# A change to a kernel

A Trainium2 kernel in raw Bass for eight cores. Each change is traced through the code before it is run; then its result is given, and at the end why.

## The inputs

From the reference program:

~~~python
kernel_name = 'mk_cond_seq_d4_seqx_r4_36b2bd'
~~~

The reference program's inputs, by name, type and shape, before any split over the cores:

~~~text
x: float32 [64, 64, 256]
cond_256: float32 [64, 64]
L0_cond_norm_w: float32 [256, 64]
L0_cond_up_w: float32 [2048, 256]
L0_cond_down_w: float32 [256, 1024]
L1_cond_attn_gamma_w: float32 [256, 64]
L1_cond_attn_beta_w: float32 [256, 64]
L1_cond_W_q: float32 [256, 256]
L1_cond_W_k: float32 [256, 256]
L1_cond_W_v: float32 [256, 256]
L1_cond_W_o: float32 [256, 256]
L1_cond_attn_alpha_w: float32 [256, 64]
L1_cond_ffn_gamma_w: float32 [256, 64]
L1_cond_ffn_beta_w: float32 [256, 64]
L1_cond_gate_w: float32 [1024, 256]
L1_cond_hidden_w: float32 [1024, 256]
L1_cond_out_w: float32 [256, 1024]
L1_cond_out_b: float32 [256]
L1_cond_ffn_alpha_w: float32 [256, 64]
L2_cond_weight: float32 [256]
L2_cond_bias: float32 [256]
L2_cond_lin_w: float32 [256, 64]
L2_cond_lin_b: float32 [256]
L3_cond_Wd: float32 [128, 256]
L3_cond_bd: float32 [128]
L3_cond_Wu: float32 [256, 128]
L3_cond_bu: float32 [256]
L3_cond_Wdd: float32 [32768, 64]
L3_cond_bdd: float32 [32768]
L3_cond_Wdu: float32 [32768, 64]
L3_cond_bdu: float32 [32768]
~~~

## The kernel

This version passes the check below. Parts that the changes do not touch are left out, as marked.

~~~python
from contextlib import ExitStack
import numpy as np
import concourse.bass as bass
from concourse import mybir
F32 = mybir.dt.float32
F32R = mybir.dt.float32r
BF16 = mybir.dt.bfloat16
I32 = mybir.dt.int32
ALU = mybir.AluOpType
ACT = mybir.ActivationFunctionType
P = 128
CORES = 8
BATCH, L, D = 64, 64, 256
C = 64
FF = 1024
BN = 128
HEAD = 16
NB = BATCH // CORES
TOK = NB * L
DC = D // P
FC = FF // P
TILES = TOK // P
BLOCKS = 2
BT = TOK // BLOCKS
BS = NB // BLOCKS
QUARTERS = 4
QW = FF // QUARTERS
HYPER = BN * D
PIECE = 2048
CHUNKS = HYPER // PIECE
PAIRS = NB // 2
MAGIC = 1.5 * 2.0 ** 23
RSQRT_SEED = float(0x5F3759DF)
SCORE_SCALE = (HEAD / D) ** 0.5
# ... lines 35 to 44 stand in the diff
def three_pass(tensor, out, stationary, moving, start, stop):
    (s_hi, s_lo), (m_hi, m_lo) = stationary, moving
    tensor.matmul(out, s_hi, m_hi, start=start, stop=False)
    tensor.matmul(out, s_hi, m_lo, start=False, stop=False)
    return tensor.matmul(out, s_lo, m_hi, start=False, stop=stop)
HYPER_AT_A, HYPER_AT_B, HYPER_AT_C = {1: (0,), 2: (1, 2), 3: (3, 4)}, {2: 7, 3: 8, 4: 9, 5: 10, 6: 11, 7: 12}, {1: 15}
QUERY, KEY, VALUE = range(3)
def build(nc, x, cond_t, cond_w, vectors, masks, w_up, w_down, w_attn, w_ffn, w_hyper, w_base, out):
    adapter = nc.dram_tensor("adapter_weights", (2 * NB, HYPER), F32, kind="Internal").ap()
    x_tiles = x.rearrange("(i p) d -> p i d", p=P)
    out_tiles = out.rearrange("(i p) d -> p i d", p=P)
    with ExitStack() as whole:
        def sem(name):
            return whole.enter_context(nc.semaphore(name))
        def sbuf(name, shape, dtype=F32, stack=whole):
            return stack.enter_context(nc.sbuf_tensor(name, shape, dtype))
        def bank(name):
            return whole.enter_context(nc.psum_tensor(name, [P, 512], F32))
        def shared(pad, *alternatives):
            made = []
            for tensors in alternatives:
                with ExitStack() as s:
                    made.append([sbuf(*t, stack=s) for t in tensors])
            def room(shape, dtype):
                return -(-int(np.prod(shape[1:])) * (2 if dtype == BF16 else 4) // 32) * 32
            sbuf(pad, [P, max(sum(room(*t[1:]) for t in tensors) for tensors in alternatives) // 4])
            return made
# ... lines 72 to 74 left out
        ones_bd = sbuf("ones_bd", [P, 32])
        warm = sbuf("warm", [P, 2])
        cond2 = sbuf("cond2", [P, 32])
# ... lines 78 to 84 stand in the diff
        rstd = sbuf("rstd", [P, TILES])
        newton = sbuf("newton", [P, 3, TILES])
# ... lines 87 to 94 stand in the diff
        y_t = sbuf("y_t", [P, DC, BT])
# ... lines 96 to 111 stand in the diff
            [("ones", [P, P], F32), ("ident_bf", [P, P], BF16),
             ("cond_in", [C, NB], F32), *((n, [P, TILES], F32) for n in ("absmax", "q_step", "q_inv", "y_scale")),
             *((n, [P, 1], F32) for n in ("abs_sum", "w_scale", "w_rec")), ("condw_in", [C, 8 * D], F32), ("ct_rows", [P, 512], F32), ("gelu", [P, 3, QW], F32), ("prod", [P, 2, FF], F32), ("rounded", [P, FF], F32),
             ("quant", [P, 2, FF], BF16), ("q_t", [P, 2, FC, P], BF16), ("wd_q", [P, FC, D], BF16),
# ... lines 116 to 135 stand in the diff
        bank_t = bank("bank_t")
        bank_h = bank("bank_h")
        bank_g = bank("bank_g")
# ... lines 139 to 143 left out
        s_ps = [bank_u0, bank_s]
        d_out = [[bank_o, bank_u0], [bank_p, bank_s]]
        def proj_bank(g, which):
            return (bank_g, bank_u1)[(3 * g + (KEY, QUERY, VALUE).index(which)) % 2]
        ct_ps = bank_s[:, :].rearrange("p (w c j b) -> p w j c b", w=2, c=DC, j=4)[:, :, :, :, 0:NB]
        ct0_ps = bank_p[:, 0:DC * NB].rearrange("p (c b) -> p c b", c=DC)
# ... lines 150 to 169 stand in the diff
        a_up_done, gelu_done, prod_done, absmax_done, small_done, round_done, quant_done = (
            sem("a_" + n) for n in ("up_done", "gelu_done", "prod_done", "absmax_done", "small_done", "round_done", "quant_done"))
        y_scale_made = sem("a_y_scale_made")
        q_turned, qt_made, a_down_done, a_resid_done = sem("q_turned"), sem("qt_made"), sem("a_down_done"), sem("a_resid_done")
        hy_done, hy_made = sem("hy_done"), sem("hy_made")
# ... lines 175 to 188 stand in the diff
        c_yt_made, c_y_turned, c_resid_done = sem("c_yt_made"), sem("c_y_turned"), sem("c_resid_done")
        wd_ld, wu_ld = ([sem(f"{w}_ld{g}") for g in range(BLOCKS)] for w in ("wd", "wu"))
        c_used = sem("c_used")
        wd_made, wu_made, stats_done, stat_step = sem("wd_made"), sem("wu_made"), sem("stats_done"), sem("stat_step")
        d_xn_made, d_turned, d_xt_made, d_xb_made, d_down_done, d_relu_done, d_out_done, d_res_made, stored = (
            sem("d_" + n) for n in ("xn_made", "turned", "xt_made", "xb_made", "down_done", "relu_done", "out_done", "res_made", "stored"))
        def slot_of(piece):
            return ring[:, piece % SLOTS]
        def loaded(piece):
            return ring_ld[piece % SLOTS], 16 * (piece // SLOTS + (piece % SLOTS >= DOWN))
        def norm_index(stage, g):
            return 2 * "BC".index(stage) + g
        with nc.Block() as block:
            @block.sync
            def _(sp):
                def load(piece, source):
                    sp.dma_start(slot_of(piece), source).then_inc(ring_ld[piece % SLOTS], 16)
                def store_chunks(i):
                    sp.wait_ge(hy_made, 2 * i + 2)
                    for j in range(4):
                        rows = adapter[:, 2 * i * PIECE:(2 * i + 2) * PIECE].rearrange("r (k j n) -> r k j n", k=2, j=4)
                        sp.dma_start(rows[:, :, j], hy_out[32 * j:32 * j + 2 * NB, i % 2]).then_inc(hy_st[i % 2], 16)
                def place_values(g):
                    if g == 0:
                        sp.wait_ge(v_zero, 1)
                    sp.wait_ge(v_made, g + 1)
                    for p in range(2):
                        for j in range(2):
                            sp.dma_start(v_bd[j * L:(j + 1) * L, g * BS + p:(g + 1) * BS:2, j].rearrange("p i a b -> p i (a b)"),
                                         v_raw[p * L:(p + 1) * L, :, j * P:(j + 1) * P]).then_inc(v_ld[g], 16)
# ... lines 219 to 225 stand in the diff
                        sp.wait_ge(up_lo_pool, 2)
# ... lines 227 to 234 stand in the diff
                        sp.wait_ge(hy_done, HYPER_PIECE.index(before) + 1)
                    load(piece, w_hyper[k])
                def load_ffn(i):
                    sp.wait_ge(hy_done, HYPER_PIECE.index(FFN_PIECE[i] - SLOTS) + 1)
# ... lines 239 to 250 left out
                for part in range(2):
                    sp.dma_start(cond2[part * C:(part + 1) * C, part * NB:(part + 1) * NB], cond_t).then_inc(cond2_ld, 16)
# ... lines 253 to 255 left out
                load(DOWN, w_down)
# ... lines 257 to 263 stand in the diff
                for k in range(2, 5):
# ... lines 265 to 291 left out
                for g in range(BLOCKS):
                    for part, (w, ld) in enumerate(((wd, wd_ld), (wu, wu_ld))):
                        rows = adapter[part * NB + g * BS:part * NB + (g + 1) * BS].rearrange("b (p f) -> p b f", p=P)
# ... lines 295 to 300 left out
            def _(pool):
# ... lines 302 to 306 left out
                pool.memset(ones[:, :], 1.0).then_inc(ones_made, 1)
                pool.memset(ones_bd[:, :], 0.0).then_inc(bd_ones_made, 1)
                for j in range(2):
                    pool.wait_ge(bd_ones_made, j + 1)
                    pool.memset(ones_bd[j * L:(j + 1) * L, j * HEAD:(j + 1) * HEAD], 1.0).then_inc(bd_ones_made, 1)
# ... lines 312 to 320 stand in the diff
                                       wa_hi[:, q].rearrange("p c f -> p (c f)").bitcast(F32), ALU.subtract).then_inc(up_lo_pool, 1)
                def split_a(t):
                    pool.wait_ge(a_hi_made, t + 1)
# ... lines 324 to 359 stand in the diff
                    pool.tensor_tensor(act_lo[:, m], act_f[:, m % 2], act_hi[:, m].bitcast(F32), ALU.subtract).then_inc(act_lo_made, 1)
                def whole_weights(g, part, half):
                    w, ld, made = ((wd, wd_ld, wd_made), (wu, wu_ld, wu_made))[part]
                    seqs = slice(g * BS + 2 * half, g * BS + 2 * half + 2)
                    pool.wait_ge(ld[g], 16)
# ... lines 365 to 372 stand in the diff
                    if m < 6:
# ... lines 374 to 377 left out
            def _(act):
# ... lines 379 to 396 left out
                def quants_out(t):
                    act.wait_ge(q_turned, t + 1)
                    wait(act, a_down_done, t - 1)
                    act.activation(q_t[:, t % 2], turned_q.rearrange("p (b c) -> p b c", c=P), ACT.Identity).then_inc(qt_made, 1)
                def hyper_out(k):
# ... lines 402 to 411 stand in the diff
                        act.wait_ge(step_done, BASE_STEPS)
# ... lines 413 to 423 stand in the diff
                up_high(0)
# ... lines 425 to 435 left out
                act.wait_ge(*loaded(DOWN))
                act.activation(wd_q[:, :, :].rearrange("p a b -> p (a b)"), slot_of(DOWN), ACT.Abs,
                               accum_out=abs_sum[:, :]).then_inc(abs_made, 1)
                act.wait_ge(ct_rows_done, 1)
# ... lines 440 to 447 stand in the diff
                        act.wait_ge(ct_done, 1)
# ... lines 449 to 451 left out
                    quants_out(t - 1)
# ... lines 453 to 460 stand in the diff
                    gelu_of(t, 3)
                    if t == 2:
                        act.wait_ge(a_resid_done, 2)
# ... lines 464 to 486 stand in the diff
                        act.wait_ge(v_ld[g - 1], 4 * 16)
                    act.activation(v_raw[:, :, :].rearrange("p a b -> p (a b)"), proj_bank(g, VALUE)[:, :], ACT.Identity).then_inc(v_made, 1)
                def exponent(b):
                    act.wait_ge(shift_done, b + 1)
                    act.activation(prob[:, b % 2], prob[:, b % 2], ACT.Exp).then_inc(exp_done, 1)
                def turned_out(b):
# ... lines 493 to 509 stand in the diff
                act.wait_ge(a_resid_done, 3)
# ... lines 511 to 523 stand in the diff
                        squares(3, sq_made)
# ... lines 525 to 530 left out
                    if b == 2:
                        ffn_high(1, 1)
# ... lines 533 to 548 stand in the diff
                    act.wait_ge(c_up_done, M + 1)
                    wait(act, c_prod_done, M - 1)
                    act.activation(silu[:, m % 2], c_u[m % 2][:, 0:BT], ACT.Silu).then_inc(silu_done, 1)
# ... lines 552 to 563 left out
                def relu(T):
                    g, i = divmod(T, 2)
                    tok = slice(i * P, (i + 1) * P)
                    act.wait_ge(d_down_done, T + 1)
                    act.activation(down[:, g, tok], d_low[i][:, 0:P], ACT.Relu, bias=b_down).then_inc(d_relu_done, 1)
                def results_out(T):
                    g, i = divmod(T, 2)
                    act.wait_ge(d_out_done, T + 1)
                    act.activation(result[:, T], d_out[g][i][:, 0:D], ACT.Copy).then_inc(d_res_made, 1)
# ... lines 573 to 589 stand in the diff
                        relu(T)
# ... lines 591 to 593 left out
            def _(dve):
# ... lines 595 to 672 left out
                def normalise(g):
                    for t in (2 * g, 2 * g + 1):
                        dve.tensor_scalar(xn[:, t], X[:, t], rstd[:, t:t + 1], None, ALU.mult).then_inc(n_xn_made, 1)
                def condition(stage, g):
# ... lines 677 to 692 stand in the diff
                    dve.tensor_tensor_reduce(out=xn[:, 2 * g + 1], in0=X[:, 2 * g + 1], in1=X[:, 2 * g + 1], scale=1.0, scalar=0.0,
                                             op0=ALU.mult, op1=ALU.add, accum_out=sumsq[:, 2 * g + 1:2 * g + 2]).then_inc(sq_dve, 1)
# ... lines 695 to 720 left out
                for t in range(TILES):
# ... lines 722 to 752 left out
                    if t == 3:
                        condition("B", 0)
                    if t == 0:
# ... lines 756 to 784 stand in the diff
                    dve.wait_ge(score_done, b + 1)
                    dve.tensor_reduce(row_max, scores, mybir.AxisListType.X, ALU.max).then_inc(max_done, 1)
                    dve.wait_ge(max_done, b + 1)
                    wait(dve, p_turned, b - 1)
                    dve.tensor_tensor(prob[:, b % 2].rearrange("p (a l) -> p a l", l=L), scores,
                                      row_max.unsqueeze(2).to_broadcast([P, 8, L]), ALU.subtract).then_inc(shift_done, 1)
                def attend(p):
# ... lines 792 to 799 stand in the diff
                    wait(dve, b_y_turned, g)
                    dve.tensor_tensor(y_t[:, :, :].rearrange("p c (b l) -> p c b l", l=L),
                                      bank_g[:, :].rearrange("p (c b l) -> p c b l", c=DC, l=L),
# ... lines 803 to 808 left out
                def last_squares(g):
                    t = 2 * g + 1
                    dve.wait_ge(b_resid_done, g + 1)
                    dve.tensor_tensor_reduce(out=xn[:, t], in0=X[:, t], in1=X[:, t], scale=1.0, scalar=0.0,
                                             op0=ALU.mult, op1=ALU.add, accum_out=sumsq[:, t:t + 1]).then_inc(sq_last, 1)
                def block_seed(g):
                    tiles = slice(2 * g, 2 * g + 2)
# ... lines 816 to 831 stand in the diff
                        dve.wait_ge(base_ld, 16)
                        for i in range(2):
                            step(dve.scalar_tensor_tensor(out=base[:, i], in0=base_in[:, 2 * i + 1], scalar=0.1,
                                                          in1=base_in[:, 2 * i], op0=ALU.mult, op1=ALU.add))
                        assert steps[0] == BASE_STEPS
                    if b == 1:
# ... lines 838 to 845 stand in the diff
                        attend((b - 3) // 2)
# ... lines 847 to 849 left out
                for i in range(3):
# ... lines 851 to 857 stand in the diff
                    dve.wait_ge(silu_done, M + 1)
                    wait(dve, act_hi_made, M - 1)
                    wait(dve, act_lo_made, M - 1)
                    dve.tensor_tensor(act_f[:, m % 2], c_u[m % 2][:, BT:2 * BT], silu[:, m % 2], ALU.mult).then_inc(c_prod_done, 1)
# ... lines 862 to 899 left out
                for m in range(FC):
# ... lines 901 to 910 left out
                    if m == 5:
                        rsqrt_step(second)
                        rsqrt_step(second, last=True)
# ... lines 914 to 920 stand in the diff
                        c_scale(0)
# ... lines 922 to 947 left out
            def _(pe):
# ... lines 949 to 1010 left out
                def turn_back():
                    for i in range(2):
                        for c in range(DC):
                            ins = pe.transpose(bank_t[:, i * D + c * P:i * D + (c + 1) * P], y_t[:, c, i * P:(i + 1) * P], ident[:, :])
                    return ins
# ... lines 1016 to 1024 stand in the diff
                    if g == 0:
                        pe.wait_ge(a_h_made, TILES)
                    else:
# ... lines 1028 to 1041 stand in the diff
                        pe.wait_ge(prod_done, QUARTERS * (TILES - 1) + 2)
                    else:
# ... lines 1044 to 1071 stand in the diff
                    wait(pe, pt_made, b)
                    if b == 0:
                        pe.wait_ge(qt_made, TILES)
# ... lines 1075 to 1077 left out
                def attend(b):
# ... lines 1079 to 1090 left out
                    for half in range(2):
                        for pair in range(2):
                            rows = slice(32 * (2 * half + pair), 32 * (2 * half + pair + 1))
                            pe.matmul(o_ps[b // 2 % 2][rows, 1, :, b % 2], ones_bd[:, :], turned[:, :, pair, half * L:(half + 1) * L],
                                      start=True, stop=True)
                    for c in range(DC):
                        for half in range(2):
                            for pair in range(2):
                                rows = slice(32 * (2 * half + pair), 32 * (2 * half + pair + 1))
                                ins = pe.matmul(o_ps[b // 2 % 2][rows, 0, c, b % 2],
                                                v_bd[:, b, :, :, c * 4 + half * 2 + pair].rearrange("p a b -> p (a b)"),
# ... lines 1102 to 1118 stand in the diff
                    if g == 0:
                        pe.wait_ge(n_hg_made, BLOCKS)
                    else:
                        pe.wait_ge(n_hg_made, BLOCKS + 1)
                    turn_back().then_inc(b_y_turned, 1)
                def c_turn(g):
                    pe.wait_ge(n_xn_made, 2 * (norm_index("C", g) + 1))
                    pe.wait_ge(b_resid_done, g + 1)
                    turn_block(g).then_inc(n_turned, 1)
                def c_up(g, m):
# ... lines 1129 to 1137 stand in the diff
                    if M == 1:
                        pe.wait_ge(pt_made, NB)
                    wait(pe, c_prod_done, M - 1)
# ... lines 1141 to 1177 left out
                def d_down(T):
# ... lines 1179 to 1187 left out
                    for s in range(2):
                        tok, here = slice((2 * i + s) * L, (2 * i + s + 1) * L), slice(s * L, (s + 1) * L)
                        for c in range(DC):
                            for half in range(2):
                                cols = slice(c * BN + half * 64, c * BN + (half + 1) * 64)
# ... lines 1193 to 1195 left out
                def d_up(T):
# ... lines 1197 to 1205 left out
                    for c in range(DC + 1):
                        for s in range(2):
                            rows, tok = slice(s * L, (s + 1) * L), slice((2 * i + s) * L, (2 * i + s + 1) * L)
# ... lines 1209 to 1314 left out
def kernel(**inputs):
# ... lines 1316 to 1323 left out
    vectors = np.concatenate([i["L1_cond_out_b"].reshape(DC, P), i["L2_cond_weight"].reshape(DC, P),
# ... lines 1325 to 1331 stand in the diff
    w_attn = np.stack([chunked(w) for w in (wq, wk, wv, i["L1_cond_W_o"].T)], 1).reshape(P, -1)
    w_ffn = np.stack([chunked(i[f"L1_cond_{a}_w"].T).reshape(P, PIECE) for a in ("gate", "hidden", "out")])
    w_hyper = np.concatenate([i["L3_cond_Wdd"].reshape(BN, DC, P, C).transpose(3, 2, 1, 0).reshape(C, HYPER),
# ... lines 1335 to 1338 left out
    shared = {
# ... lines 1340 to 1342 left out
    shared = {k: np.ascontiguousarray(a) for k, a in shared.items()}
    in_maps = []
    for core in range(CORES):
# ... lines 1346 to 1353 left out
    result = run_bass_kernel_spmd(nc, in_maps, core_ids=list(range(CORES)))
    return np.concatenate([result.results[core]["out"].reshape(NB, L, D) for core in range(CORES)])
~~~

## The check

Each version is built for the chip and then run in the instruction-level simulator with its race detector on. The run must end, and the outputs must be finite and agree with the reference within bounds. A version can fail by a data race, a semaphore race, a deadlock, NaN or inf, wrong values, a read of memory that it has not written, or a refusal by the build. The simulator fills memory that was never written with NaN and refuses most reads of bytes that still belong to an earlier tile.

## Change 1, to the kernel above

~~~diff
--- before.py
+++ after.py
@@ -35,10 +35,10 @@
 C_NORM, C_AG, C_AB, C_AA, C_FG, C_FB, C_FA, C_LIN = range(8)
 CT_STEPS, BASE_STEPS = 6, 8
 SLOTS = 4
-UP_01, UP_23, DOWN, ATTN = range(4)
+UP_01, UP_23, DOWN = range(3)
 FFN_AFTER = 7
-HYPER_PIECE = [4 + k + (3 if k >= FFN_AFTER else 0) for k in range(CHUNKS)]
-FFN_PIECE = [4 + FFN_AFTER + i for i in range(3)]
+HYPER_PIECE = [3 + k + (3 if k >= FFN_AFTER else 0) for k in range(CHUNKS)]
+FFN_PIECE = [3 + FFN_AFTER + i for i in range(3)]
 def wait(eng, sem, value):
     if value > 0:
         eng.wait_ge(sem, value)
@@ -78,7 +78,7 @@
         vec = sbuf("vec", [P, 11])
         out_b, l2_w, l2_b, lin_b, b_up = (vec[:, 2 * i:2 * i + 2] for i in range(5))
         b_down = vec[:, 10:11]
-        mask = sbuf("mask", [P, 2])
+        mask = sbuf("mask", [P, 6])
         CT = sbuf("CT", [P, 8, DC, NB])
         l2_w2 = sbuf("l2_w2", [P, DC])
         sumsq = sbuf("sumsq", [P, TILES])
@@ -87,8 +87,8 @@
         stats = sbuf("stats", [P, TILES, 6])
         moments = sbuf("moments", [P, TILES, 2])
         base = sbuf("base", [P, 2, D])
-        wb_hi = sbuf("wb_hi", [P, 4, DC, D], F32R)
-        wb_lo = sbuf("wb_lo", [P, 4, DC, D], F32R)
+        wb = sbuf("wb", [P, 4, DC, D])
+        hb = [sbuf(f"hb{g}", [P, DC, BT]) for g in range(BLOCKS)]
         h = sbuf("h", [P, DC, BT])
         h_hi = [sbuf(f"h_hi{g}", [P, DC, BT], F32R) for g in range(BLOCKS)]
         h_lo = [sbuf(f"h_lo{g}", [P, DC, BT], F32R) for g in range(BLOCKS)]
@@ -96,16 +96,14 @@
         v_bd = sbuf("v_bd", [P, NB, 2, HEAD, 8])
         hy_out = sbuf("hy_out", [P, 2, 2, 512])
         recip = sbuf("recip", [P, DC, P])
-        o_norm = sbuf("o_norm", [P, DC, P])
         s_max = sbuf("s_max", [P, 2, 8])
         (ring,), (wd, wu) = shared(
             "ring_pad", [("ring", [P, SLOTS, PIECE], F32)], [("wd", [P, NB, D], F32), ("wu", [P, NB, D], F32)])
-        (wa_hi, wa_lo), (km1_hi, km1_lo, q1_hi, q1_lo, o0_hi, o0_lo, o1_hi, o1_lo) = shared(
+        (wa_hi, wa_lo), (km1, q1, o0, o1) = shared(
             "up_pad",
             [(n, [P, QUARTERS, DC, 2 * QW], F32R) for n in ("wa_hi", "wa_lo")],
-            [(n, [P, 4, DC * BS, L], F32R) for n in ("km1_hi", "km1_lo")]
-            + [(n, [P, DC * BS, 2, L], F32R) for n in ("q1_hi", "q1_lo")]
-            + [(n, [P, DC, BT], F32R) for n in ("o0_hi", "o0_lo", "o1_hi", "o1_lo")])
+            [("km1", [P, 4, DC * BS, L], F32), ("q1", [P, DC * BS, 2, L], F32)]
+            + [(n, [P, DC, BT], F32) for n in ("o0", "o1")])
         (ones, ident_bf, cond_in, absmax, q_step, q_inv, y_scale, abs_sum, w_scale, w_rec,
           condw_in, ct_rows, gelu, prod, rounded, quant, q_t, wd_q, base_in, a_h, a_hi, a_lo), (wc_hi, wc_lo) = shared(
             "ffn_pad",
@@ -116,20 +114,17 @@
              ("base_in", [P, 4, D], F32), ("a_h", [P, 2, DC, P], F32), ("a_hi", [P, 2, DC, P], F32R),
              ("a_lo", [P, 2, DC, P], F32R)],
             [("wc_hi", [P, 3, PIECE], F32R), ("wc_lo", [P, 3, PIECE], F32R)])
-        (km0_hi, km0_lo), (act_hi, act_lo) = shared(
-            "km_pad", [(n, [P, 4, DC * BS, L], F32R) for n in ("km0_hi", "km0_lo")],
+        (km0,), (act_hi, act_lo) = shared(
+            "km_pad", [("km0", [P, 4, DC * BS, L], F32)],
             [(n, [P, FC, BT], F32R) for n in ("act_hi", "act_lo")])
-        (q0_hi, q0_lo, k_hi, k_lo, prob, prob_t, v_raw), (silu, act_f, x_t, x_b, result, down) = shared(
+        (q0, prob, prob_t, v_raw), (silu, act_f, x_t, x_b, result, down) = shared(
             "attn_pad",
-            [(n, [P, DC * BS, 2, L], F32R) for n in ("q0_hi", "q0_lo")]
-            + [(n, [P, DC * BS, L], F32R) for n in ("k_hi", "k_lo")]
+            [("q0", [P, DC * BS, 2, L], F32)]
             + [(n, [P, 2, 512], F32) for n in ("prob", "prob_t")] + [("v_raw", [P, 2, D], F32)],
             [(n, [P, 2, BT], F32) for n in ("silu", "act_f")]
             + [(n, [P, 2, DC, BT], F32) for n in ("x_t", "x_b")]
             + [("result", [P, TILES, D], F32), ("down", [P, 2, BT], F32)])
-        km = [(km0_hi, km0_lo), (km1_hi, km1_lo)]
-        q_parts = [(q0_hi, q0_lo), (q1_hi, q1_lo)]
-        o_parts = [(o0_hi, o0_lo), (o1_hi, o1_lo)]
+        km, q_half, attended = [km0, km1], [q0, q1], [o0, o1]
         bank_u0, bank_u1 = bank("bank_u0"), bank("bank_u1")
         bank_o = bank("bank_o")
         bank_p = bank("bank_p")
@@ -150,20 +145,19 @@
         ya_ps = bank_s[:, 0:D]
         turned_q = bank_p[:, :].bitcast(BF16)
         o_ps = [bank[:, :].rearrange("p (w c s l) -> p w c s l", w=2, c=DC, s=2) for bank in (bank_o, bank_u1)]
-        cond_in_ld, condw_ld, cond2_ld, vec_ld, base_ld = (
-            sem(n) for n in ("cond_in_ld", "condw_ld", "cond2_ld", "vec_ld", "base_ld"))
+        cond_in_ld, condw_ld, cond2_ld, vec_ld, base_ld, wb_ld = (
+            sem(n) for n in ("cond_in_ld", "condw_ld", "cond2_ld", "vec_ld", "base_ld", "wb_ld"))
         x_ld = [sem(f"x_ld{g}") for g in range(BLOCKS)]
         up_ld = [sem(f"up_ld{q}") for q in range(QUARTERS)]
         ring_ld = [sem(f"ring_ld{s}") for s in range(SLOTS)]
-        cond2_zero, ident_made, ones_made, bd_ones_made, v_zero, km_zero = (
-            sem(n) for n in ("cond2_zero", "ident_made", "ones_made", "bd_ones_made", "v_zero", "km_zero"))
+        cond2_zero, ident_made, ones_made, bd_ones_made, v_zero = (
+            sem(n) for n in ("cond2_zero", "ident_made", "ones_made", "bd_ones_made", "v_zero"))
         ct0_done, ct_rows_done, ct_rows_made, ct_done, tanh_made, step_done = (
             sem(n) for n in ("ct0_done", "ct_rows_done", "ct_rows_made", "ct_done", "tanh_made", "step_done"))
         up_hi_made, up_lo_dve, up_lo_pool = sem("up_hi_made"), sem("up_lo_dve"), sem("up_lo_pool")
         abs_made, abs_summed, w_rec_made, wdq_made = (
             sem("abs_made"), sem("abs_summed"), sem("w_rec_made"), sem("wdq_made"))
-        attn_hi_made, attn_lo_made, ffn_hi_made, ffn_lo_made = (
-            sem("attn_hi_made"), sem("attn_lo_made"), sem("ffn_hi_made"), sem("ffn_lo_made"))
+        ffn_hi_made, ffn_lo_made = sem("ffn_hi_made"), sem("ffn_lo_made")
         sq_act, sq_dve, sq_made, sq_last = (sem(n) for n in ("sq_act", "sq_dve", "sq_made", "sq_last"))
         a_xn_made, a_turned, a_h_made, a_hi_made, a_lo_dve, a_lo_pool = (
             sem(n) for n in ("a_xn_made", "a_turned", "a_h_made", "a_hi_made", "a_lo_dve", "a_lo_pool"))
@@ -175,14 +169,12 @@
         hy_st = [sem(f"hy_st{i}") for i in range(2)]
         n_xn_made, n_turned, n_hg_made, n_h_made, n_hi_made, n_lo_made = (
             sem("n_" + n) for n in ("xn_made", "turned", "hg_made", "h_made", "hi_made", "lo_made"))
-        k_done, q_done, v_done, k_hi_made, k_lo_made, q_hi_made, q_lo_made, v_made = (
-            sem("b_" + n) for n in ("k_done", "q_done", "v_done", "k_hi_made", "k_lo_made", "q_hi_made", "q_lo_made", "v_made"))
-        km_hi_placed, km_lo_placed = sem("b_km_hi_placed"), sem("b_km_lo_placed")
+        k_done, q_done, v_done, km_made, q_made, v_made = (
+            sem("b_" + n) for n in ("k_done", "q_done", "v_done", "km_made", "q_made", "v_made"))
         v_ld = [sem(f"b_v_ld{g}") for g in range(BLOCKS)]
         score_done, max_done, shift_done, exp_done, p_turned, pt_made, pv_done = (
             sem("b_" + n) for n in ("score_done", "max_done", "shift_done", "exp_done", "p_turned", "pt_made", "pv_done"))
-        recip_done, on_made, o_hi_made, o_lo_made, proj_done = (
-            sem("b_" + n) for n in ("recip_done", "on_made", "o_hi_made", "o_lo_made", "proj_done"))
+        recip_done, on_made, proj_done = sem("b_recip_done"), sem("b_on_made"), sem("b_proj_done")
         b_yt_made, b_y_turned, b_resid_done = sem("b_yt_made"), sem("b_y_turned"), sem("b_resid_done")
         c_up_done, silu_done, c_prod_done, act_hi_made, act_lo_made, c_y_done = (
             sem("c_" + n) for n in ("up_done", "silu_done", "prod_done", "act_hi_made", "act_lo_made", "y_done"))
@@ -219,7 +211,9 @@
                 def load_hyper(k):
                     piece = HYPER_PIECE[k]
                     before = piece - SLOTS
-                    if before == UP_01:
+                    if before < 0:
+                        pass
+                    elif before == UP_01:
                         sp.wait_ge(up_lo_pool, 1)
                         sp.wait_ge(up_lo_dve, 1)
                     elif before == UP_23:
@@ -227,8 +221,6 @@
                         sp.wait_ge(up_lo_dve, 2)
                     elif before == DOWN:
                         sp.wait_ge(wdq_made, 1)
-                    elif before == ATTN:
-                        sp.wait_ge(attn_lo_made, 2)
                     elif before in FFN_PIECE:
                         sp.wait_ge(ffn_lo_made, 2 * (FFN_PIECE.index(before) + 1))
                     else:
@@ -257,7 +249,7 @@
                 sp.dma_start(condw_in[:, D:8 * D], cond_w[:, D:8 * D]).then_inc(condw_ld, 16)
                 sp.dma_start(vec[:, :], vectors).then_inc(vec_ld, 16)
                 sp.dma_start(mask[:, :], masks).then_inc(vec_ld, 16)
-                load(ATTN, w_attn)
+                sp.dma_start(wb[:, :, :, :].rearrange("p a c d -> p (a c d)"), w_attn).then_inc(wb_ld, 16)
                 load_hyper(0)
                 load_hyper(1)
                 sp.dma_start(base_in[:, :, :], w_base).then_inc(base_ld, 16)
@@ -312,9 +304,6 @@
                 pool.wait_ge(bd_ones_made, 3)
                 pool.wait_ge(ident_made, 2)
                 pool.tensor_copy(ident_bf[:, :], ident[:, :]).then_inc(ident_made, 1)
-                def zero_keys(g):
-                    for part in range(2):
-                        pool.memset(km[g][part][:, :, :, :].rearrange("p a b c -> p (a b c)").bitcast(F32), 0.0).then_inc(km_zero, 1)
                 def split_up(q):
                     pool.wait_ge(up_hi_made, q + 1)
                     pool.tensor_tensor(wa_lo[:, q].rearrange("p c f -> p (c f)"), slot_of(q // 2)[:, (q % 2) * 1024:(q % 2 + 1) * 1024],
@@ -324,36 +313,18 @@
                     if t >= 2:
                         pool.wait_ge(a_up_done, QUARTERS * (t - 1))
                     pool.tensor_tensor(a_lo[:, t % 2], a_h[:, t % 2], a_hi[:, t % 2].bitcast(F32), ALU.subtract).then_inc(a_lo_pool, 1)
-                def split_attention(i):
-                    cols = slice(i * 1024, (i + 1) * 1024)
-                    pool.wait_ge(attn_hi_made, i + 1)
-                    pool.tensor_tensor(wb_lo[:, 2 * i:2 * i + 2].rearrange("p a b c -> p (a b c)"), slot_of(ATTN)[:, cols],
-                                       wb_hi[:, 2 * i:2 * i + 2].rearrange("p a b c -> p (a b c)").bitcast(F32),
-                                       ALU.subtract).then_inc(attn_lo_made, 1)
-                def attended_low(p):
-                    g, i = divmod(p, 2)
-                    pool.wait_ge(o_hi_made, p + 1)
-                    pool.tensor_tensor(o_parts[g][1][:, :, i * P:(i + 1) * P], o_norm[:, :, :],
-                                       o_parts[g][0][:, :, i * P:(i + 1) * P].bitcast(F32), ALU.subtract).then_inc(o_lo_made, 1)
                 split_up(0)
                 split_up(3)
                 split_a(1)
-                zero_keys(0)
-                split_attention(0)
                 split_a(2)
-                split_attention(1)
                 pool.memset(v_bd[:, :, :, :, :].rearrange("p a b c d -> p (a b c d)"), 0.0).then_inc(v_zero, 1)
                 split_a(3)
-                pool.wait_ge(a_up_done, QUARTERS * TILES)
-                zero_keys(1)
                 for i in range(3):
                     for half in range(2):
                         cols = slice(half * 1024, (half + 1) * 1024)
                         pool.wait_ge(ffn_hi_made, 2 * i + half + 1)
                         pool.tensor_tensor(wc_lo[:, i, cols], slot_of(FFN_PIECE[i])[:, cols], wc_hi[:, i, cols].bitcast(F32),
                                            ALU.subtract).then_inc(ffn_lo_made, 1)
-                for p in range(PAIRS - 1):
-                    attended_low(p)
                 def act_low(M):
                     m = M % FC
                     pool.wait_ge(act_hi_made, M + 1)
@@ -365,8 +336,6 @@
                     pool.tensor_tensor(w[:, seqs], w[:, seqs], base[:, part].unsqueeze(1).to_broadcast([P, 2, D]),
                                        ALU.add).then_inc(made, 1)
                 for m in range(FC):
-                    if m == 2:
-                        attended_low(3)
                     act_low(m)
                 for m in range(FC):
                     act_low(FC + m)
@@ -402,10 +371,6 @@
                     act.wait_ge(hy_done, k + 1)
                     wait(act, hy_st[k // 2 % 2], 4 * 16 * (k // 4))
                     act.activation(hy_out[:, k // 2 % 2, k % 2], bank_h[:, :], ACT.Copy, scale=0.1).then_inc(hy_made, 1)
-                def attention_high(i):
-                    act.wait_ge(*loaded(ATTN))
-                    act.activation(wb_hi[:, 2 * i:2 * i + 2].rearrange("p a b c -> p (a b c)"), slot_of(ATTN)[:, i * 1024:(i + 1) * 1024],
-                                   ACT.Identity).then_inc(attn_hi_made, 1)
                 def ffn_high(i, half):
                     if i == half == 0:
                         act.wait_ge(a_resid_done, TILES)
@@ -413,11 +378,8 @@
                     act.wait_ge(*loaded(FFN_PIECE[i]))
                     cols = slice(half * 1024, (half + 1) * 1024)
                     act.activation(wc_hi[:, i, cols], slot_of(FFN_PIECE[i])[:, cols], ACT.Identity).then_inc(ffn_hi_made, 1)
-                def norm_high(stage, g):
-                    n = norm_index(stage, g)
-                    act.wait_ge(n_h_made, n + 1)
-                    if stage == "C":
-                        act.wait_ge(v_done, g + 1)
+                def norm_high(g):
+                    act.wait_ge(n_h_made, BLOCKS + g + 1)
                     act.activation(h_hi[g][:, :, :], h[:, :, :], ACT.Identity).then_inc(n_hi_made, 1)
                 act.wait_ge(x_ld[0], 16)
                 squares(0, sq_act)
@@ -440,8 +402,6 @@
                 act.activation(ct_rows[:, :], bank_s[:, :], ACT.Identity).then_inc(ct_rows_made, 1)
                 for t in range(1, TILES):
                     gelu_of(t, 0)
-                    if t == 1:
-                        attention_high(0)
                     gelu_of(t, 1)
                     if t == 1:
                         act.wait_ge(vec_ld, 32)
@@ -453,8 +413,6 @@
                     if t + 1 < TILES:
                         a_high(t + 1)
                     hyper_out(HYPER_AT_A[t][0])
-                    if t == 1:
-                        attention_high(1)
                     if t == 2:
                         act.wait_ge(a_resid_done, 1)
                         squares(0, sq_made)
@@ -464,23 +422,12 @@
                         squares(1, sq_made)
                         hyper_out(2)
                     if t == 3:
-                        norm_high("B", 0)
                         hyper_out(4)
-                def keys_out(g):
-                    act.wait_ge(k_done, g + 1)
-                    wait(act, km_hi_placed, 4 * g)
-                    act.activation(k_hi[:, :, :].rearrange("p a b -> p (a b)"), proj_bank(g, KEY)[:, :], ACT.Identity).then_inc(k_hi_made, 1)
-                def place_keys_low(g):
-                    act.wait_ge(k_lo_made, g + 1)
-                    act.wait_ge(km_zero, 2 * g + 2)
-                    for j in range(4):
-                        rows = slice(32 * j, 32 * (j + 1))
-                        act.activation(km[g][1][rows, j], k_lo[rows], ACT.Identity).then_inc(km_lo_placed, 1)
                 def queries_out(g):
                     act.wait_ge(q_done, g + 1)
                     for half in range(2):
-                        act.activation(q_parts[g][0][:, :, half], proj_bank(g, QUERY)[:, :].rearrange("p (a l) -> p a l", l=L),
-                                       ACT.Identity, scale=mask[:, half:half + 1]).then_inc(q_hi_made, 1)
+                        act.activation(q_half[g][:, :, half], proj_bank(g, QUERY)[:, :].rearrange("p (a l) -> p a l", l=L),
+                                       ACT.Identity, scale=mask[:, half:half + 1]).then_inc(q_made, 1)
                 def values_out(g):
                     act.wait_ge(v_done, g + 1)
                     if g:
@@ -493,17 +440,11 @@
                     act.wait_ge(p_turned, b + 1)
                     wait(act, pv_done, b - 1)
                     act.activation(prob_t[:, b % 2], bank_p[:, :], ACT.Identity).then_inc(pt_made, 1)
-                def attended_high(p):
-                    g, i = divmod(p, 2)
-                    act.wait_ge(on_made, p + 1)
-                    act.activation(o_parts[g][0][:, :, i * P:(i + 1) * P], o_norm[:, :, :], ACT.Identity).then_inc(o_hi_made, 1)
                 def squares_b(g):
                     act.wait_ge(b_resid_done, g + 1)
                     squares(2 * g, sq_made)
-                keys_out(0)
                 hyper_out(5)
                 queries_out(0)
-                place_keys_low(0)
                 quants_out(3)
                 values_out(0)
                 hyper_out(6)
@@ -511,13 +452,9 @@
                 squares(2, sq_made)
                 act.activation(warm[:, 1:2], ones_bd[:, 0:1], ACT.Exp)
                 for b in range(NB):
-                    if b == 2:
-                        norm_high("B", 1)
                     if b == 3:
-                        keys_out(1)
                         ffn_high(2, 1)
                         queries_out(1)
-                        place_keys_low(1)
                     exponent(b)
                     if b == 0:
                         act.wait_ge(a_resid_done, 4)
@@ -533,16 +470,13 @@
                         ffn_high(2, 0)
                     if b == 3:
                         values_out(1)
-                        attended_high(0)
-                    if b == 5:
-                        attended_high(1)
                     if b == 7:
                         squares_b(0)
                     if b in HYPER_AT_B:
                         hyper_out(HYPER_AT_B[b])
                 turned_out(7)
                 hyper_out(13)
-                norm_high("C", 0)
+                norm_high(0)
                 hyper_out(14)
                 def silu_of(g, m):
                     M = g * FC + m
@@ -573,17 +507,13 @@
                 for g in range(BLOCKS):
                     for m in range(FC):
                         silu_of(g, m)
-                        if g == 0 and m == 2:
-                            attended_high(3)
                         act_high(g, m)
-                        if g == 0 and m == 0:
-                            attended_high(2)
                         if g == 0 and m in HYPER_AT_C:
                             hyper_out(HYPER_AT_C[m])
                         if g == 0 and m == 4:
                             squares_b(1)
                         if g == 0 and m == 6:
-                            norm_high("C", 1)
+                            norm_high(1)
                 for g in range(BLOCKS):
                     bias_up(g)
                     for T in (2 * g, 2 * g + 1):
@@ -677,16 +607,17 @@
                     n = norm_index(stage, g)
                     gamma, beta = (C_AG, C_AB) if stage == "B" else (C_FG, C_FB)
                     seqs = slice(g * BS, (g + 1) * BS)
-                    h4 = h[:, :, :].rearrange("p c (b l) -> p c b l", l=L)
+                    h4 = (hb[g] if stage == "B" else h)[:, :, :].rearrange("p c (b l) -> p c b l", l=L)
                     dve.wait_ge(n_turned, n + 1)
-                    wait(dve, n_hi_made, n)
+                    if stage == "C":
+                        wait(dve, n_hi_made, g)
                     dve.tensor_tensor(h4, bank_t[:, :].rearrange("p (c b l) -> p c b l", c=DC, l=L),
                                       CT[:, gamma, :, seqs].unsqueeze(3).to_broadcast([P, DC, BS, L]), ALU.mult).then_inc(n_hg_made, 1)
                     dve.wait_ge(n_hg_made, n + 1)
                     dve.tensor_tensor(h4, h4, CT[:, beta, :, seqs].unsqueeze(3).to_broadcast([P, DC, BS, L]),
                                       ALU.add).then_inc(n_h_made, 1)
-                def condition_low(stage, g):
-                    dve.wait_ge(n_hi_made, norm_index(stage, g) + 1)
+                def condition_low(g):
+                    dve.wait_ge(n_hi_made, g + 1)
                     dve.tensor_tensor(h_lo[g][:, :, :], h[:, :, :], h_hi[g][:, :, :].bitcast(F32), ALU.subtract).then_inc(n_lo_made, 1)
                 def first_squares(g):
                     dve.wait_ge(x_ld[g], 16)
@@ -756,29 +687,15 @@
                         quantise(0)
                     if t >= 2:
                         a_residual(t - 1)
-                    if t == 3:
-                        condition_low("B", 0)
                     if t >= 1:
                         quantise(t)
                     if t == 1:
                         a_residual(0)
-                def keys_low(g):
-                    dve.wait_ge(k_hi_made, g + 1)
-                    wait(dve, km_lo_placed, 4 * g)
-                    dve.tensor_tensor(k_lo[:, :, :].rearrange("p a b -> p (a b)"), proj_bank(g, KEY)[:, :],
-                                      k_hi[:, :, :].rearrange("p a b -> p (a b)").bitcast(F32), ALU.subtract).then_inc(k_lo_made, 1)
-                def place_keys(g):
-                    dve.wait_ge(k_hi_made, g + 1)
-                    dve.wait_ge(km_zero, 2 * g + 2)
+                def keys_out(g):
+                    dve.wait_ge(k_done, g + 1)
                     for j in range(4):
-                        rows = slice(32 * j, 32 * (j + 1))
-                        dve.tensor_copy(km[g][0][rows, j], k_hi[rows]).then_inc(km_hi_placed, 1)
-                def queries_low(g):
-                    for half in range(2):
-                        dve.wait_ge(q_hi_made, 2 * g + 2)
-                        dve.scalar_tensor_tensor(out=q_parts[g][1][:, :, half], in0=proj_bank(g, QUERY)[:, :].rearrange("p (a l) -> p a l", l=L),
-                                                 scalar=mask[:, half:half + 1], in1=q_parts[g][0][:, :, half].bitcast(F32),
-                                                 op0=ALU.mult, op1=ALU.subtract).then_inc(q_lo_made, 1)
+                        dve.tensor_scalar(km[g][:, j].rearrange("p a b -> p (a b)"), proj_bank(g, KEY)[:, :],
+                                          mask[:, 2 + j:3 + j], None, ALU.mult).then_inc(km_made, 1)
                 def shift(b):
                     scores = s_ps[b % 2][:, :].rearrange("p (a l) -> p a l", l=L)
                     row_max = s_max[:, b % 2]
@@ -792,8 +709,8 @@
                     dve.wait_ge(pv_done, 2 * p + 2)
                     dve.reciprocal(recip[:, :, :], o_ps[p % 2][:, 1].rearrange("p c s l -> p c (s l)")).then_inc(recip_done, 1)
                     dve.wait_ge(recip_done, p + 1)
-                    wait(dve, o_lo_made, p)
-                    dve.tensor_tensor(o_norm[:, :, :], o_ps[p % 2][:, 0].rearrange("p c s l -> p c (s l)"), recip[:, :, :],
+                    g, i = divmod(p, 2)
+                    dve.tensor_tensor(attended[g][:, :, i * P:(i + 1) * P], o_ps[p % 2][:, 0].rearrange("p c s l -> p c (s l)"), recip[:, :, :],
                                       ALU.mult).then_inc(on_made, 1)
                 def b_scale(g):
                     dve.wait_ge(proj_done, g + 1)
@@ -816,16 +733,13 @@
                     dve.wait_ge(sq_made, TILES + g + 1)
                     dve.wait_ge(sq_last, g + 1)
                     rsqrt_seed(sumsq[:, tiles], tiles, 1.0 / D, 1e-6)
-                keys_low(0)
-                place_keys(0)
-                queries_low(0)
+                dve.wait_ge(vec_ld, 32)
+                keys_out(0)
                 for b in range(NB):
                     if b == 2:
                         condition("B", 1)
                     if b == 3:
-                        keys_low(1)
-                        place_keys(1)
-                        queries_low(1)
+                        keys_out(1)
                     shift(b)
                     if b == 0:
                         a_residual(3)
@@ -838,8 +752,6 @@
                         dve.wait_ge(sq_made, 4)
                         rsqrt(sumsq[:, 2:4], slice(2, 4), 1.0 / D, 1e-6)
                         normalise(1)
-                    if b == 2:
-                        condition_low("B", 1)
                     if b == 6:
                         b_scale(0)
                     if b in (3, 5):
@@ -851,7 +763,7 @@
                     rsqrt_step(slice(0, 2), last=(i == 2))
                 normalise(0)
                 condition("C", 0)
-                condition_low("C", 0)
+                condition_low(0)
                 attend(2)
                 def activate(g, m):
                     M = g * FC + m
@@ -914,7 +826,7 @@
                         normalise(1)
                     if m == 6:
                         condition("C", 1)
-                        condition_low("C", 1)
+                        condition_low(1)
                 for m in range(FC):
                     activate(1, m)
                     if m == 1:
@@ -1016,9 +928,8 @@
                 def project(g, which):
                     for o in range(DC):
                         for c in range(DC):
-                            ins = three_pass(pe, proj_bank(g, which)[:, o * BT:(o + 1) * BT],
-                                             (wb_hi[:, which, c, o * P:(o + 1) * P], wb_lo[:, which, c, o * P:(o + 1) * P]),
-                                             (h_hi[g][:, c], h_lo[g][:, c]), c == 0, c == DC - 1)
+                            ins = pe.matmul(proj_bank(g, which)[:, o * BT:(o + 1) * BT], wb[:, which, c, o * P:(o + 1) * P],
+                                            hb[g][:, c], start=(c == 0), stop=(c == DC - 1))
                     return ins
                 def b_turn(g):
                     pe.wait_ge(n_xn_made, 2 * (norm_index("B", g) + 1))
@@ -1028,14 +939,12 @@
                         pe.wait_ge(n_hg_made, 1)
                     turn_block(g).then_inc(n_turned, 1)
                 def keys(g):
-                    n = norm_index("B", g)
-                    pe.wait_ge(n_hi_made, n + 1)
-                    pe.wait_ge(n_lo_made, n + 1)
+                    pe.wait_ge(n_h_made, norm_index("B", g) + 1)
                     if g == 0:
-                        pe.wait_ge(attn_lo_made, 2)
+                        pe.wait_ge(wb_ld, 16)
                         pe.wait_ge(w_rec_made, 1)
                     else:
-                        pe.wait_ge(q_lo_made, 2)
+                        pe.wait_ge(q_made, 2)
                     project(g, KEY).then_inc(k_done, 1)
                 def queries(g):
                     if g == 0:
@@ -1044,28 +953,26 @@
                         pe.wait_ge(v_made, 1)
                     project(g, QUERY).then_inc(q_done, 1)
                 def values(g):
-                    pe.wait_ge(k_lo_made, g + 1)
+                    pe.wait_ge(km_made, 4 * (g + 1))
                     for i in range(2):
                         for c in range(DC):
                             tok = slice(i * P, (i + 1) * P)
-                            ins = three_pass(pe, proj_bank(g, VALUE)[:, i * D:(i + 1) * D], (h_hi[g][:, c, tok], h_lo[g][:, c, tok]),
-                                             (wb_hi[:, 2, c], wb_lo[:, 2, c]), c == 0, c == DC - 1)
+                            ins = pe.matmul(proj_bank(g, VALUE)[:, i * D:(i + 1) * D], hb[g][:, c, tok], wb[:, VALUE, c],
+                                            start=(c == 0), stop=(c == DC - 1))
                     ins.then_inc(v_done, 1)
                 def score(b):
                     g, s = divmod(b, BS)
                     if s == 0:
-                        pe.wait_ge(q_lo_made, 2 * g + 2)
-                        pe.wait_ge(km_hi_placed, 4 * (g + 1))
-                        pe.wait_ge(km_lo_placed, 4 * (g + 1))
+                        pe.wait_ge(q_made, 2 * g + 2)
+                        pe.wait_ge(km_made, 4 * (g + 1))
                     if b == 0:
                         pe.wait_ge(prod_done, QUARTERS * TILES)
                     if b == 1:
                         pe.wait_ge(a_resid_done, TILES)
                     wait(pe, shift_done, b - 1)
                     for c in range(DC):
-                        ins = three_pass(pe, s_ps[b % 2][:, c * 256:(c + 1) * 256],
-                                         [m[:, c * BS + s].rearrange("p a b -> p (a b)") for m in q_parts[g]],
-                                         [m[:, :, c * BS + s] for m in km[g]], True, True)
+                        ins = pe.matmul(s_ps[b % 2][:, c * 256:(c + 1) * 256], q_half[g][:, c * BS + s].rearrange("p a b -> p (a b)"),
+                                        km[g][:, :, c * BS + s], start=True, stop=True)
                     ins.then_inc(score_done, 1)
                 def turn_probs(b):
                     pe.wait_ge(exp_done, b + 1)
@@ -1102,17 +1009,15 @@
                                                 turned[:, c, pair, half * L:(half + 1) * L], start=True, stop=True)
                     ins.then_inc(pv_done, 1)
                 def b_out(g):
-                    pe.wait_ge(o_hi_made, 2 * (g + 1))
-                    pe.wait_ge(o_lo_made, 2 * (g + 1))
+                    pe.wait_ge(on_made, 2 * (g + 1))
                     if g == 0:
-                        pe.wait_ge(q_lo_made, 2 * BLOCKS)
+                        pe.wait_ge(q_made, 2 * BLOCKS)
                     else:
                         pe.wait_ge(b_yt_made, 1)
                     for o in range(DC):
                         for c in range(DC):
-                            ins = three_pass(pe, bank_g[:, o * BT:(o + 1) * BT],
-                                             (wb_hi[:, 3, c, o * P:(o + 1) * P], wb_lo[:, 3, c, o * P:(o + 1) * P]),
-                                             [part[:, c] for part in o_parts[g]], c == 0, c == DC - 1)
+                            ins = pe.matmul(bank_g[:, o * BT:(o + 1) * BT], wb[:, 3, c, o * P:(o + 1) * P],
+                                            attended[g][:, c], start=(c == 0), stop=(c == DC - 1))
                     ins.then_inc(proj_done, 1)
                 def b_turn_back(g):
                     pe.wait_ge(b_yt_made, g + 1)
@@ -1129,9 +1034,8 @@
                     M = g * FC + m
                     cols = slice(m * P, (m + 1) * P)
                     if m == 0:
-                        n = norm_index("C", g)
-                        pe.wait_ge(n_hi_made, n + 1)
-                        pe.wait_ge(n_lo_made, n + 1)
+                        pe.wait_ge(n_hi_made, g + 1)
+                        pe.wait_ge(n_lo_made, g + 1)
                     if M == 0:
                         pe.wait_ge(ffn_lo_made, 4)
                         pe.wait_ge(shift_done, NB)
@@ -1325,7 +1229,8 @@
                               i["L2_cond_bias"].reshape(DC, P), i["L2_cond_lin_b"].reshape(DC, P),
                               i["L3_cond_bu"].reshape(DC, P), i["L3_cond_bd"].reshape(1, P)]).T
     row = np.arange(P)
-    masks = np.stack([(row % 32 // HEAD == half) * SCORE_SCALE for half in range(2)], 1).astype(np.float32)
+    masks = np.stack([(row % 32 // HEAD == half) * SCORE_SCALE for half in range(2)]
+                     + [row // 32 == j for j in range(4)], 1).astype(np.float32)
     w_up = i["L0_cond_up_w"].T.reshape(DC, P, 2, QUARTERS, QW).transpose(3, 1, 0, 2, 4).reshape(QUARTERS, P, DC * 2 * QW)
     wq, wk = (i[f"L1_cond_W_{a}"].T.reshape(D, 2, 2, 4, HEAD).transpose(0, 1, 3, 2, 4).reshape(D, D) for a in "qk")
     wv = i["L1_cond_W_v"].T.reshape(D, 8, 2, HEAD).transpose(0, 2, 3, 1).reshape(D, D)
~~~

### Trace

1. The hunks, in order.
- Constants: ATTN goes; every hyper and FFN piece number drops by one.
- Buffers: `mask` becomes [P, 6]; `wb_hi`/`wb_lo` become `wb` plus `hb[g]`; `o_norm` goes.
- Pads: `up_pad`, `km_pad` and `attn_pad` hold single F32 `km`, `q`, `o`.
- Semaphores: new `wb_ld`, `km_made`, `q_made`; attention hi/lo ones go.
- SP: `before < 0` branch, ATTN branch removed, direct `wb` load.
- Pool: `zero_keys`, `split_attention`, `attended_low` and one `a_up_done` wait go.
- ACT: `attention_high`, `keys_out`, `place_keys_low`, `attended_high` go; `norm_high` serves C only.
- DVE: B conditions into `hb[g]`; `keys_out` writes `km[g]` with masks; `attend` writes `attended[g]`.
- PE: single fp32 matmuls and new waits.
- Host: `masks` gains four columns.

2. Ring numbers. HYPER_PIECE = 3..9, then 13..21; FFN_PIECE = 10, 11, 12. `loaded(piece)` still adds one when `piece % SLOTS >= DOWN`, with DOWN 2. Piece 2: slot 2, value 16. Piece 3 (hyper 0): slot 3, value 16, and it is now that slot's first load. Piece 4: slot 0, value 16, correct because UP pieces use `up_ld`. Piece 5: slot 1, 16. Pieces 6 and 7: 32 on slots 2 and 3. Every count equals the number of loads on that slot.

3. Are slots reused too early? Hyper 0 has before = -1 and an unused slot. Hyper 1 has before 0 and waits for Pool's and DVE's first splits. Pool starts with `split_up(0)`; the DVE order is left out, but the same count guarded this slot before. Hyper 2 has before 1 and waits for 2 and 2. Hyper 3 has before 2 and waits `wdq_made` 1. Hyper 4 has before 3 and waits `hy_done` 1. FFN 10 has before 6, index 3, so `hy_done` 4. Hyper 8 is piece 14, before 10, so `ffn_lo_made` 2. Hyper 15 is piece 21, before 17, hyper 11, so 12. Each names the previous occupant. Hyper 0 waits less and hyper 1 only for the first splits, so no new cycle appears.

4. `wb` and operands. `wb` holds 4*2*256 = 2048 words, the size `w_attn` had in a ring slot, in the same order. PE waits `wb_ld` 16 in `keys(0)` before its first use. Both matmul operands are F32, with at most 128 stationary columns and 256 moving; outputs of 256 words stay in one bank. Legal.

5. Key masks. `km[g][:, j]` is [P, 8, 64], 512 contiguous, written whole as bank times `mask[:, 2+j]`. Host column 2+j is 1 where row // 32 == j, giving the old block placement with zeros elsewhere, so no zero fill is required. Projection values are finite, so no NaN from 0. DVE waits `vec_ld` 32; vec and mask give 16 each, so both have landed. ACT has its own wait of 32 at t == 1. The DRAM declaration of masks is left out and decides nothing here.

6. Projection banks. g=0: KEY bank_g, QUERY bank_u1, VALUE bank_g. g=1: u1, g, u1. VALUE(0) overwrites KEY(0) after `km_made` 4, all four DVE reads. KEY(1) waits `q_made` 2, both ACT reads. QUERY(1) waits `v_made` 1. VALUE(1) waits `km_made` 8. `b_out(0)` waits `q_made` 4. Each bank's reader is waited for.

7. Did `keys(0)` lose cover for stage A readers of bank_g by dropping `n_hi_made` and `n_lo_made`? It waits `n_h_made` 1, from `condition("B", 0)` at t == 3. Only `a_residual(2)` lies between there and `quantise(3)`, which needs the products of tile 3; those precede the condition in the DVE stream. VectorE is a strict FIFO queue, per the Trainium skill's "PSUM — Partial Sum Buffer". `w_rec_made` stays. The residual reads `ya_ps`, in bank_s as named. The bank assignment of the A quarters is left out; nothing printed shows an open reader.

8. `h` and `hb`. Each `hb[g]` is written once as a product and, after `n_hg_made`, in place; `keys(g)` waits `n_h_made` g+1. Counts reach 3 and 4 in C, matching `BLOCKS + g + 1`. `n_hi_made` now counts 1, 2, matching `condition_low`, `c_up`, and C1's wait of 1 before it overwrites `h`. The `v_done` wait goes with the projections' reads of `h_hi`, which no longer exist.

9. `up_pad`: km1 at 0-8 KiB, q1 8-12, o0 12-14, o1 14-16, all under `wa_hi`. The removed `a_up_done` wait guarded the zero fill. Now km1 is first written after `k_done` 2, q1 after `q_done` 2, o0 after `pv_done` 2. All are PE increments behind the up matmuls, and the Trainium skill's "TensorE: Matmul & The Clock Gate" says matmuls finish in program order. Closed.

10. `attn_pad`: q0 0-4 KiB, prob 4-8, prob_t 8-12, v_raw 12-14. The other side is silu/act_f 0-4, x_t 4-8, x_b 8-12, result 12-16, down 16-18. silu is written after `c_up_done`, behind the scores. x_t and x_b now lie over prob and prob_t, whose last readers are PE's `turn_probs(7)` and `attend(7)`; stage D writes follow later PE work. v_raw is last read by DMAs counted on `v_ld[1]`; `attend`'s opening lines are left out, but it needs v_bd from them. `result` comes after `d_out_done`. km0 lies under act_hi only, written after stage C matmuls.

11. `attended`. `attend(p)` writes slice i of o0/o1 once, so the dropped `o_lo_made` wait has nothing to guard. `b_out` waits `on_made` 2 then 4. `on_made` still rises once per pair for left-out bank guards.

12. Deadlock at b == 3. DVE's `keys_out(1)` waits `k_done` 2; PE's `keys(1)` needs `n_h_made` 2 (DVE b == 2) and `q_made` 2 (ACT's prologue). `values(1)` needs those DVE writes, and ACT's `queries_out(1)` needs only `q_done` 2. In the prologue, ACT no longer stands between `k_done` and `km_made`. No cycle. SBUF use shrinks: wb/hb by 4 KiB, o_norm 1, attn_pad 4.

13. No fault was found. The riskiest new access is KEY(0) into bank_g behind the lighter wait, closed by `n_h_made` 1 following the tile 3 products on DVE. Removing the F32R splits makes the values closer, not worse. The forecast is a pass.

Verdict before the run: it passes the check (chance of passing: 87 in 100).

### Result

The version passed the check. It also gave the right result on a Trainium2 chip.

## Why change 1 passed

A near version failed with a data race:

~~~text
PsumBankConflict: PSUM bank conflict (core 0): DVE READ(bank_g) and the earlier Activation READ(bank_g) both use PSUM bank 6, partitions 0-31, and nothing orders them: the earlier instruction is Activation instruction #42 and engine DVE is only synchronized with Activation instructions through #40.
Prior Instruction I-366 : ACT Activation wait:S[b_k_done]>=1 out=[dt.float32@km0_set+1536:[[2048, 128], [1, 512]]] in=[dt.float32@bank_g_set:[[512, 128], [1, 512]], 0, dt.float32@mask_set+5:[[6, 128], [1, 1]], 0] func=ActivationFunctionType.Identity  update:S[b_km_act]++1
[cut]
~~~

From that version to this one (the hunks that bear on the fault; 3 others are left out):

~~~diff
--- before.py
+++ after.py
@@ -50,5 +50,4 @@
 HYPER_AT_A, HYPER_AT_B, HYPER_AT_C = {1: (0,), 2: (1, 2), 3: (3, 4)}, {2: 7, 3: 8, 4: 9, 5: 10, 6: 11, 7: 12}, {1: 15}
 QUERY, KEY, VALUE = range(3)
-KEYS_ACT = 3
 def build(nc, x, cond_t, cond_w, vectors, masks, w_up, w_down, w_attn, w_ffn, w_hyper, w_base, out):
     adapter = nc.dram_tensor("adapter_weights", (2 * NB, HYPER), F32, kind="Internal").ap()
@@ -425,8 +424,4 @@
                     if t == 3:
                         hyper_out(4)
-                def keys_out(g):
-                    act.wait_ge(k_done, g + 1)
-                    act.activation(km[g][:, KEYS_ACT].rearrange("p a b -> p (a b)"), proj_bank(g, KEY)[:, :], ACT.Identity,
-                                   scale=mask[:, 2 + KEYS_ACT:3 + KEYS_ACT]).then_inc(km_act, 1)
                 def queries_out(g):
                     act.wait_ge(q_done, g + 1)
@@ -449,5 +444,4 @@
                     act.wait_ge(b_resid_done, g + 1)
                     squares(2 * g, sq_made)
-                keys_out(0)
                 hyper_out(5)
                 queries_out(0)
@@ -702,7 +695,6 @@
                     dve.wait_ge(k_done, g + 1)
                     for j in range(4):
-                        if j != KEYS_ACT:
-                            dve.tensor_scalar(km[g][:, j].rearrange("p a b -> p (a b)"), proj_bank(g, KEY)[:, :],
-                                              mask[:, 2 + j:3 + j], None, ALU.mult).then_inc(km_dve, 1)
+                        dve.tensor_scalar(km[g][:, j].rearrange("p a b -> p (a b)"), proj_bank(g, KEY)[:, :],
+                                          mask[:, 2 + j:3 + j], None, ALU.mult).then_inc(km_made, 1)
                 def shift(b):
                     scores = s_ps[b % 2][:, :].rearrange("p (a l) -> p a l", l=L)
@@ -962,6 +954,5 @@
                     project(g, QUERY).then_inc(q_done, 1)
                 def values(g):
-                    pe.wait_ge(km_act, g + 1)
-                    pe.wait_ge(km_dve, 3 * (g + 1))
+                    pe.wait_ge(km_made, 4 * (g + 1))
                     for i in range(2):
                         for c in range(DC):
~~~

The easiest place to break is the split of a key projection into four masked copies, because all four read one PSUM bank. For g = 0, `proj_bank(0, KEY)` is `bank_g`. The passing `keys_out` runs `for j in range(4):` on DVE alone, after `dve.wait_ge(k_done, g + 1)`, so one in-order queue makes every read. PE's `pe.wait_ge(km_made, 4 * (g + 1))` then holds the VALUE projection, which writes the same bank and which ACT later reads.

The near version gave j = `KEYS_ACT` = 3 to ACT and the other three to DVE, both behind `k_done` only. The message names that ACT read: its output is `km0_set+1536` (3 × 512) and its scale is `mask_set+5` (2 + 3). Its DVE partner is not printed; it is likely one of the three `tensor_scalar` reads. DVE knew ACT only through #40, and the read is #42.

The rule comes from the message and from the Trainium skill's "PSUM — Partial Sum Buffer": two engines on one bank and quadrant must be ordered, reads included. The kernel before the change was safe because `keys_low` waited for `k_hi_made`, ACT's read.

The trace in hindsight. The forecast was right. Step 6 decided it: "VALUE(0) overwrites KEY(0) after `km_made` 4, all four DVE reads" is true and leaves one reader engine. It never says why one engine matters, though: ACT and DVE reads of `bank_g` must themselves be ordered. Step 13 names the KEY(0) write as the riskiest access and misses this.

The piece numbers, ring counts, pad offsets and the SBUF savings of 4, 1 and 4 KiB recount correctly.

Step 7 rests on left-out lines for the tile 3 products and the stage A banks, and step 10 on those opening `attend`. Step 13's claim on values was a guess about accuracy. The passing check settles these doubts for the simulator; the chip run gave the right result.

To carry over. When copies out of one PSUM bank are moved or divided between ACT and DVE, check that the engines' reads of that bank are ordered with each other, not merely that both follow the matmul.
